# A change to a kernel

A Trainium2 kernel in raw Bass. Each change is traced through the code before it is run; then its result is given, and at the end why.

## The inputs

From the reference program:

~~~python
kernel_name = 'mk_decoder_preln_d4_seqx_r4_be1b2a'
~~~

The reference program's inputs, by name, type and shape:

~~~text
x: float32 [4, 512, 256]
ctx_1024: float32 [4, 64, 256]
fside_BxS2_0: float32 [4, 64]
mask_BxS2_bf1: bool [4, 64]
mask_BxS2_bk0: bool [4, 64]
L0_attn_in_proj_w: float32 [128, 256]
L0_attn_log_decay: float32 [64]
L0_attn_frequency: float32 [64]
L0_attn_coupling: float32 [4, 16, 16]
L0_attn_out_proj_w: float32 [256, 128]
L0_attn_gate_w: float32 [256, 256]
L0_attn_gate_b: float32 [256]
L0_attn_n1_g: float32 [256]
L0_attn_n1_b: float32 [256]
L0_attn_n2_g: float32 [256]
L0_attn_n2_b: float32 [256]
L0_attn_mlp_w1: float32 [1024, 256]
L0_attn_mlp_b1: float32 [1024]
L0_attn_mlp_w2: float32 [256, 1024]
L0_attn_mlp_b2: float32 [256]
L0_xattn_wq: float32 [256, 256]
L0_xattn_bq: float32 [256]
L0_xattn_wk: float32 [256, 256]
L0_xattn_bk: float32 [256]
L0_xattn_wv: float32 [256, 256]
L0_xattn_bv: float32 [256]
L0_xattn_wo: float32 [256, 256]
L0_xattn_bo: float32 [256]
L0_ffn_ln1_g: float32 [256]
L0_ffn_ln1_b: float32 [256]
L0_ffn_w1: float32 [1024, 256]
L0_ffn_b1: float32 [1024]
L0_ffn_ln2_g: float32 [1024]
L0_ffn_ln2_b: float32 [1024]
L0_ffn_w2: float32 [256, 1024]
L0_ffn_b2: float32 [256]
L1_attn_Wq: float32 [256, 128]
L1_attn_bq: float32 [128]
L1_attn_Wk: float32 [256, 128]
L1_attn_bk: float32 [128]
L1_attn_Wv: float32 [256, 128]
L1_attn_bv: float32 [128]
L1_attn_Wg: float32 [256, 128]
L1_attn_bg: float32 [128]
L1_attn_Wo: float32 [128, 256]
L1_attn_bo: float32 [256]
L1_attn_gamma: float32 [256]
L1_attn_beta: float32 [256]
L1_xattn_ln_m_g: float32 [256]
L1_xattn_ln_m_b: float32 [256]
L1_xattn_ln_l_g: float32 [256]
L1_xattn_ln_l_b: float32 [256]
L1_xattn_Wq: float32 [256, 1024]
L1_xattn_Wkv: float32 [256, 2048]
L1_xattn_Wout: float32 [1024, 256]
L1_ffn_Wq: float32 [256, 512]
L1_ffn_bq: float32 [512]
L1_ffn_bn_gamma: float32 [64]
L1_ffn_bn_beta: float32 [64]
L1_ffn_sub_key0: float32 [32, 32]
L1_ffn_sub_key1: float32 [32, 32]
L1_ffn_expert_down: float32 [256, 256]
L1_ffn_expert_up: float32 [256, 256]
L2_attn_Wq: float32 [256, 256]
L2_attn_bq: float32 [256]
L2_attn_Wk: float32 [256, 256]
L2_attn_bk: float32 [256]
L2_attn_Wv: float32 [256, 256]
L2_attn_bv: float32 [256]
L2_attn_Wo: float32 [256, 256]
L2_attn_bo: float32 [256]
L2_attn_attn_scale: float32 [1]
L2_xattn_ln_x_g: float32 [256]
L2_xattn_ln_x_b: float32 [256]
L2_xattn_ln_l_g: float32 [256]
L2_xattn_ln_l_b: float32 [256]
L2_xattn_qn_g: float32 [64]
L2_xattn_kn_g: float32 [64]
L2_xattn_Wq: float32 [256, 1024]
L2_xattn_Wkv: float32 [256, 2048]
L2_xattn_Wout: float32 [1024, 256]
L2_xattn_bout: float32 [256]
L2_ffn_router_w: float32 [8, 256]
L2_ffn_w1: float32 [256, 3072]
L2_ffn_w2: float32 [3072, 256]
L3_attn_w_q: float32 [256, 256]
L3_attn_w_k: float32 [256, 256]
L3_attn_w_v: float32 [256, 256]
L3_attn_w_o: float32 [256, 256]
L3_attn_b_o: float32 [256]
L3_attn_rel_k: float32 [257, 16]
L3_attn_rel_v: float32 [257, 16]
L3_xattn_ln_x_w: float32 [256]
L3_xattn_ln_x_b: float32 [256]
L3_xattn_ln_l_w: float32 [256]
L3_xattn_ln_l_b: float32 [256]
L3_xattn_Wq: float32 [256, 512]
L3_xattn_Wkv: float32 [256, 1024]
L3_xattn_q_scale: float32 [64]
L3_xattn_k_scale: float32 [64]
L3_xattn_Wo: float32 [512, 256]
L3_xattn_ln_o_w: float32 [256]
L3_xattn_ln_o_b: float32 [256]
L3_ffn_Wg: float32 [8, 256]
L3_ffn_W1: float32 [8, 512, 256]
L3_ffn_b1: float32 [8, 512]
L3_ffn_W2: float32 [8, 512, 256]
L3_ffn_b2: float32 [8, 512]
L3_ffn_W3: float32 [8, 256, 512]
L3_ffn_b3: float32 [8, 256]
~~~

## The kernel

This version passes the check below. Parts that the changes do not touch are left out, as marked.

~~~python
from contextlib import ExitStack, contextmanager
import numpy as np
import concourse.bass as bass
from concourse import mybir
F32 = mybir.dt.float32
ALU = mybir.AluOpType
ACT = mybir.ActivationFunctionType
AX = mybir.AxisListType
P = 128
D = 256
KC = D // P
B = 4
T = 512
TT = T // P
NT = B * TT
EPS = 1e-5
FIRST, LAST = 0, 12
@contextmanager
def signals(nc, *names):
    with ExitStack() as st:
        sems = [st.enter_context(nc.semaphore(n)) for n in names]
        yield sems
        for s in sems:
            nc.gpsimd.sem_clear(s)
        nc.all_engine_barrier()
class Order:
    def __init__(self, eng, sem):
        self.eng, self.sem, self.n = eng, sem, 0
    def mark(self, ins):
        self.n += 1
        ins.then_inc(self.sem, 1)
        return self.n
    def wait(self):
        if self.n:
            self.eng.wait_ge(self.sem, self.n)
    def do(self, ins):
        self.mark(ins)
        self.wait()
# ... lines 39 to 44 left out
        sb = self.sb
        self.x = sb("x_res", [P, NT, D])
        self.ident = sb("ident", [P, P])
        self.ones = sb("ones", [P, P])
        self.half = sb("neg_half", [P, 64])
        self.zeros = sb("zero_rows", [P, D])
        self.vecs = sb("feature_vectors", [P, dram["vecs"].shape[1]])
        self.ps = ctx.enter_context(nc.psum_tensor("psum_banks", [P, 8, 512], F32))
# ... lines 53 to 65 left out
        self.stage_rows = ()
# ... lines 67 to 71 left out
    def row(self, n):
        a, b = self.slots_r[n]
        return self.rows[:, a - self.first_row:b - self.first_row]
    def weight(self, name, ctx):
        src = self.dram[name]
        return Loaded(self.sb("w_" + name, list(src.shape), ctx, src.dtype), src)
    const = weight
    def load(self, sp, what, late=False):
# ... lines 80 to 83 left out
    def wait_weights(self, sp, late=False):
        sp.wait_ge(self.weights_loaded[late], 16 * self.loads[late])
    def sb(self, name, shape, ctx=None, dtype=F32):
        self.used[name] = n = self.used.get(name, 0) + 1
        name = name if n == 1 else f"{name}_{n}"
        return (ctx or self.ctx).enter_context(self.nc.sbuf_tensor(name, shape, dtype))
class Loaded:
    def __init__(self, dst, src):
        self.dst, self.src = dst, src
# ... lines 93 to 96 left out
    def __init__(self, k, ctx, sems, name, twice=True, gain=None, offset=None, tiles=TT, rows=P, eps=EPS, eps2=EPS):
        (self.s_stats, self.s_aggr, self.s_rstd, self.s_normed, self.s_turned, self.s_ready, self.s_pool) = sems
        self.k, self.twice, self.gain, self.offset, self.tiles, self.rows = k, twice, gain, offset, tiles, rows
        self.eps, self.eps2 = eps, eps2
        self.stat = k.sb(name + "_stat", [P, tiles, 6], ctx)
        self.mv = k.sb(name + "_mv", [P, tiles, 2], ctx)
        self.rs = k.sb(name + "_rstd", [P, 4, tiles], ctx)
# ... lines 104 to 117 left out
        rs, var = self.rs, self.mv[0:r, :, 1]
# ... lines 119 to 130 left out
    def pe(self, pe, src, banks, chunks=KC):
# ... lines 132 to 138 left out
    def act(self, act, dst, banks, chunks=KC):
# ... lines 140 to 152 left out
def norm_all(k, st, twice=True, gain=None, offset=None, rows=None, once=None, load=(), later=()):
    nc = k.nc
    xT = k.sb("batches_normed_T", [P, KC, B * T], st)
# ... lines 156 to 158 left out
        rows = k.sb("batches_normed", [P, NT, D], ts) if rows is None else rows
        stat = k.sb("norm_stat", [P, NT, 6], ts)
        mv = k.sb("norm_mv", [P, NT, 2], ts)
        rs = k.sb("norm_rstd", [P, 4, NT], ts)
        with nc.Block() as block:
            @block.sync
            def _(sp):
                k.load(sp, [*k.stage_rows, *load])
                k.load(sp, later, late=True)
                k.wait_weights(sp)
# ... lines 169 to 237 left out
        xT = norm_all(k, st, gain=k.vec("L0_ffn_ln1_g"), offset=k.vec("L0_ffn_ln1_b"), load=(w1, w2))
# ... lines 239 to 259 left out
            def _(pe):
                pe.wait_ge(abs_summed, 2)
                pe.matmul(k.ps[:, 0, 0:2], k.ones[:, :], asum[:, :], start=True, stop=True).then_inc(summed, 1)
# ... lines 263 to 305 left out
                def _(pool):
                    o = Order(pool, s_pool)
                    for t in range(TT):
                        pool.wait_ge(s_aggr, t + 1)
                        o.do(pool.tensor_scalar(rs[:, 0, t:t + 1], mv[:, t, 1:2], EPS, 1.0, ALU.add, ALU.mult))
                        pool.tensor_tensor(rs[:, 1, t:t + 1], rs[:, 0, t:t + 1], k.half[:, 0:1],
                                           ALU.pow).then_inc(s_rstd, 1)
# ... lines 313 to 365 left out
        xT = norm_all(k, st, gain=k.vec("L0_attn_n1_g"), offset=k.vec("L0_attn_n1_b"), once=once,
                      load=(w_in, w_out, coup, gate, w1, w2, count))
# ... lines 368 to 405 left out
            def _(pe):
                for i in range(2):
                    pe.matmul(k.ps[:, i, 0:D], coup[:, 0, i * P:(i + 1) * P], w_out[:, 0, :], start=True,
                              stop=True).then_inc(coupled, 1)
# ... lines 410 to 458 left out
                def _(pool):
                    n2.pool(pool)
# ... lines 461 to 507 left out
class Product:
    def __init__(self, dst, pairs, rows, n, add=None, mult=None, row=None, stats=None):
        self.dst, self.pairs, self.rows, self.n, self.stats = dst, pairs, rows, n, stats
        self.add, self.mult, self.row = add, mult, row
def project(k, products, batch=None):
# ... lines 513 to 559 left out
    def __init__(self, halves, scores, chunks, mask=None):
        self.halves = halves
        self.scores = scores
# ... lines 563 to 565 left out
    def __init__(self, rows, parts, store=None):
        self.rows, self.parts = rows, parts
        self.store = store
def attend(k, items, heads, ahead=()):
# ... lines 570 to 585 left out
        tot = k.sb("exp_sum", [P, 4], st)
        inv = k.sb("inv_sum", [P, 4], st)
# ... lines 588 to 680 left out
            def _(pool):
                for j in range(N):
                    pool.wait_ge(inverted, j + 1)
                    w = prob[:, j % PB, 0:sum(items[j].halves)]
                    pool.tensor_scalar(w, w, inv[:, j % 4:j % 4 + 1], 1.0, ALU.mult, ALU.mult).then_inc(shared, 1)
# ... lines 686 to 715 left out
def output_projection(k, b, o, wo, width, bias_row=None, gain_row=None, offset_row=None, oT=None, before=None):
# ... lines 717 to 722 left out
        stat = k.sb("out_stat", [P, TT, 6], st)
        mv = k.sb("out_mv", [P, TT, 2], st)
        rs = k.sb("out_rstd", [P, 2, TT], st)
# ... lines 726 to 746 left out
            def _(act):
                for c in range(0 if given else C):
                    act.wait_ge(turned, c + 1)
                    act.copy(oT[:, c, :], k.ps[:, c % 4, :]).then_inc(moved, 1)
# ... lines 751 to 788 left out
                def _(pool):
                    pool.wait_ge(aggr, TT)
                    pool.tensor_scalar(rs[:, 0, :], mv[:, :, 1], EPS, 1.0, ALU.add, ALU.mult).then_inc(shifted, 1)
                    pool.wait_ge(shifted, 1)
                    pool.tensor_tensor(rs[:, 1, :], rs[:, 0, :], k.half[:, 0:TT], ALU.pow).then_inc(rstd, 1)
def l0_xattn(k):
    nc = k.nc
    NK = 64
    with ExitStack() as st:
        wq, wk, wv, wo = (k.weight("L0_xattn_" + n, st) for n in ("wq", "wk", "wv", "wo"))
# ... lines 799 to 801 left out
        xT = norm_all(k, st, twice=False,
                      load=(wq, wk, wv, wo, ctxT, mask8, logw))
        kT = k.sb("keys_T", [P, KC, B, NK], st)
# ... lines 805 to 807 left out
            def _(dve):
                for i in range(2):
                    dve.tensor_copy(ctx2[:, :, :, i, :], ctxT[:, :, :].rearrange("p c (b n) -> p c b n", b=B))\
                        .then_inc(doubled, 1)
        v = k.sb("values", [2 * NK, B, D], st)
# ... lines 813 to 819 left out
            def _(dve):
                dve.tensor_scalar(logw[:, 0, :], logw[:, 0, :], 1e-20, 2.0 ** 20, ALU.add,
                                  ALU.mult).then_inc(shifted, 1)
                dve.wait_ge(logged, 1)
                dve.tensor_scalar(logw[:, 0, :], logw[:, 0, :], -20 * float(np.log(2.0)), None,
                                  ALU.add).then_inc(shifted, 1)
            @block.scalar
            def _(act):
                act.wait_ge(shifted, 1)
                act.activation(logw[:, 0, :], logw[:, 0, :], ACT.Ln).then_inc(logged, 1)
        qT = k.sb("queries_T", [P, KC, T], st)
        km = k.sb("keys_by_head", [P, B, 16, NK], st)
        vb = k.sb("values_in_pairs", [P, B, 8, 32], st)
        o = k.sb("attended", [P, TT, D], st)
# ... lines 834 to 836 left out
        tot = k.sb("exp_sum", [P, 4, 8], st)
        inv = k.sb("inv_sum", [P, 4, 8], st)
        with signals(nc, "zeroed", "spread") as (zeroed, spread), nc.Block() as block:
            @block.gpsimd
            def _(pool):
                pool.memset(vb[:, :, :, :], 0.0).then_inc(zeroed, 1)
# ... lines 843 to 907 left out
                def _(pool):
                    for i in range(N):
                        pool.wait_ge(maxed, i + 1)
                        pool.tensor_tensor(prob[:, i % 3, :, :], prob[:, i % 3, :, :],
                                           mx[:, i % 4, :].unsqueeze(2).to_broadcast([P, 8, NK]),
                                           ALU.subtract).then_inc(below, 1)
# ... lines 914 to 944 left out
def l2_attn(k):
    nc = k.nc
    GR, HG, W = 4, 4, 512
    PER = GR * TT
    ITEMS, NG = B * PER, B * GR
    SLOTS = ITEMS + 11
    with ExitStack() as st:
        wq, wk, wv, wo = (k.weight(n, st) for n in ("L2_padded_Wq", "L2_padded_Wk", "L2_attn_Wv", "L2_padded_Wo"))
        block_mask = k.const("block_mask", st)
        spread = k.const("spread_sums", st)
        bq, bk, scale = k.vec("L2_padded_bq"), k.vec("L2_padded_bk"), k.vec("L2_scale")
        bv, bo = k.row("L2_attn_bv"), k.row("L2_attn_bo")
        stat = k.sb("token_stat", [P, TT, 6], st)
        mv = k.sb("token_mv", [P, TT, 2], st)
        rs = k.sb("token_rstd", [P, 2, TT], st)
        xr = k.sb("batch_normed", [P, TT, D], st)
        xT = k.sb("batch_normed_T", [P, KC, T], st)
        qT = k.sb("queries_T", [P, 2, GR, T], st)
        kT = k.sb("keys_T", [P, 2, GR, T], st)
# ... lines 964 to 968 left out
        inv = k.sb("inv_sum", [P, 2, T], st)
        oT = k.sb("attended_T", [P, GR, T], st)
        ps = k.ps
# ... lines 972 to 1004 left out
            def _(sp):
                for w in (wq, wk, wv, wo, block_mask, spread, *k.stage_rows):
                    whole = tuple(slice(None) for _ in w.src.shape)
                    sp.dma_start(w.dst[whole], w.src[whole]).then_inc(loaded, 16)
# ... lines 1009 to 1216 left out
                def batch_stats(b, t):
                    dve.bn_stats(stat[:, t, :], x(b, t)).then_inc(stats, 1)
# ... lines 1219 to 1224 left out
                def batch_scale(b, t):
                    dve.wait_ge(aggr, TT * (b + 1))
                    dve.wait_ge(rstd, b + 1)
                    if b:
                        dve.wait_ge(x_turned, KC * b)
                    dve.tensor_scalar(xr[:, t, :], x(b, t), mv[:, t, 0:1], rs[:, 1, t:t + 1], ALU.subtract,
                                      ALU.mult).then_inc(normed, 1)
# ... lines 1232 to 1305 left out
    pairs, a = H // 2, H // 8
    if a == 2:
        values = [0, 1, 2, 3, 4, 5, 8, 9, 12, 13]
        outs = [16, 17, 20, 21, 24, 25, 28, 29]
        turns = [26, 27]
        stats, spread, shift = 16, 21, 10
    else:
        values = [0, 1, 2, 3, 4]
        outs = [5, 8, 9, 12]
        turns = [14, 15]
        stats, spread, shift = 5, 10, 3
    return values, outs, turns, stats, spread, shift
def latent_attention(k, pre, H, names, unit=None, mask=None, bias_row=None, gain_row=None, offset_row=None):
    nc = k.nc
    NC = 64
# ... lines 1321 to 1323 left out
    PAIRS = W // P
# ... lines 1325 to 1334 left out
        wq, wkv, wo = (k.weight(pre + n, st) for n in ("Wq", "Wkv", w_out))
# ... lines 1336 to 1338 left out
        xT = k.sb("batch_normed_T", [P, KC, T], st)
        xr = k.sb("batch_normed", [P, TT, D], st)
        qT = k.sb("queries_T", [P, 2, PAIRS, T], st)
        kT = k.sb("keys_T", [P, PAIRS, NC + T + NC], st)
        v = k.sb("values", [P, TT, W], st)
# ... lines 1344 to 1349 left out
        tot = k.sb("exp_sum", [P, 4, 2], st)
        inv = k.sb("inv_sum", [P, 4, 2], st)
        stat = k.sb("batch_stat", [P, TT, 6], st)
        mv = k.sb("batch_mv", [P, TT, 2], st)
        rs = k.sb("batch_rstd", [P, 2, TT], st)
# ... lines 1355 to 1793 left out
                def batch_stats(b, t):
                    dve.bn_stats(stat[:, t, :], x(b, t)).then_inc(stats, 1)
# ... lines 1796 to 1799 left out
                def batch_scale(b, t):
                    if t == 0:
                        dve.wait_ge(rstd, b + 1)
                        if b:
                            dve.wait_ge(norm_turned, KC * b)
                    dve.tensor_scalar(xr[:, t, :], x(b, t), mv[:, t, 0:1], rs[:, 1, t:t + 1], ALU.subtract,
                                      ALU.mult).then_inc(normed, 1)
# ... lines 1807 to 1966 left out
def l1_attn(k):
    nc = k.nc
    C = 16
    NCH = T // C
# ... lines 1971 to 1973 left out
        ws = {n: k.weight("L1_attn_" + n, st) for n in ("Wq", "Wk", "Wv", "Wg", "Wo")}
        mask8 = k.const("head_mask8", st)
        diag = k.const("chunk_diagonal", st)
        rows = k.sb("batches_normed", [P, NT, D], st)
        xT = norm_all(k, st, twice=False, rows=rows,
                      load=[*ws.values(), mask8, diag])
        q = k.sb("queries_decayed", [P, 2, NCH, C], st)
        kT = k.sb("keys_T", [P, NCH, C], st)
        g = k.sb("gates_T", [P, NCH, C], st)
        v = k.sb("values", [P, TT, P], st)
# ... lines 1984 to 1994 left out
            def _(pool):
                pool.memset(zero[:, :], 0.0).then_inc(zeroed, 1)
                pool.memset(state[:, 0, :], 0.0).then_inc(zeroed, 1)
# ... lines 1998 to 2013 left out
                def _(act):
                    act.activation(g[:, :, :], g[:, :, :], ACT.Sigmoid).then_inc(gated, 1)
                    act.wait_ge(turned, 1)
                    act.copy(kdt[:, :, :], k.ps[:, 3, :].rearrange("p (t s) -> p t s", t=TT)).then_inc(moved, 1)
                    act.wait_ge(outed, 1)
                    act.copy(oT[:, 0, :], k.ps[:, 2, :]).then_inc(moved, 1)
                @block.gpsimd
                def _(pool):
                    for t in range(TT):
                        pool.tensor_tensor(vm[:, t, :, :], v[:, t, :].unsqueeze(1).to_broadcast([P, PER, P]),
                                           mask8[:, :].unsqueeze(2).to_broadcast([P, PER, P]),
                                           ALU.mult).then_inc(spread, 1)
# ... lines 2026 to 2121 left out
def l1_ffn(k):
    nc = k.nc
    NG, KEYS, QC, HEADS, LOW = 16, 32, 4, 8, 8
    ps = k.ps
    with ExitStack() as st:
        wq, down, up = (k.weight(n, st) for n in ("L1_ffn_Wq", "L1_ffn_expert_down", "L1_ffn_expert_up"))
        keys = k.weight("L1_sub_keys", st)
# ... lines 2129 to 2131 left out
        stat = k.sb("token_stat", [P, NT, 6], st)
        mv = k.sb("token_mv", [P, NT, 2], st)
        rs = k.sb("token_rstd", [P, 2, NT], st)
        xr = k.sb("batch_normed", [P, 2, TT, D], st)
        xT = k.sb("batches_normed_T", [P, KC, B * T], st)
        q = k.sb("queries_T", [P, QC, B * T], st)
# ... lines 2138 to 2145 left out
        inv = k.sb("query_inverse", [P, NT, NG], st)
# ... lines 2147 to 2151 left out
        tot = k.sb("key_sums", [P, 2, 2, NG], st)
        both = k.sb("pair_inverse", [P, 2, HEADS], st)
        low = k.sb("near_weights", [P, 2, HEADS, LOW], st)
        high = k.sb("far_weights", [P, 2, HEADS, KEYS - LOW], st)
        far = k.sb("far_columns", [P, 2, P], st)
        pairs = k.sb("pair_weights", [P, 2, HEADS, D], st)
# ... lines 2158 to 2160 left out
        with signals(nc, "loaded", "stats", "aggr", "shift", "rstd", "normed", "x_turned", "x_moved", "q_projected",
# ... lines 2162 to 2175 left out
            def _(sp):
                for w in (wq, keys, pair_mean, group4, down, up):
                    whole = tuple(slice(None) for _ in w.src.shape)
                    sp.dma_start(w.dst[whole], w.src[whole]).then_inc(loaded, 16)
            LOADS = 16 * 6
            @block.tensor
            def _(pe):
                def turn(b):
# ... lines 2184 to 2191 left out
                def queries(b, first, last):
# ... lines 2193 to 2217 left out
                def scores(t):
# ... lines 2219 to 2244 left out
                def outputs(t):
# ... lines 2246 to 2290 left out
            def _(act):
# ... lines 2292 to 2295 left out
                def move_queries(b, first, last):
                    for c in range(first, last):
                        act.wait_ge(q_projected, QC * b + c + 1)
                        act.activation(q[:, c, b * T:(b + 1) * T], ps[:, 2 + c, :], ACT.Identity, bias=bq[:, c:c + 1],
                                       scale=1.0).then_inc(q_made, 1)
# ... lines 2301 to 2321 left out
                def exps(t):
# ... lines 2323 to 2328 left out
                    for g in range(NG):
                        ins = act.activation(e[:, t % 3, g, :], s[:, t % 2, g, 0:KEYS], ACT.Exp,
                                             scale=inv[:, t, g:g + 1])
# ... lines 2332 to 2409 left out
            def _(dve):
                def batch_stats(b):
                    for t in range(TT * b, TT * b + TT):
                        dve.bn_stats(stat[:, t, :], x(t)).then_inc(stats, 1)
                    dve.wait_ge(stats, TT * (b + 1))
                    for t in range(TT * b, TT * b + TT):
                        dve.bn_aggr(mv[:, t, :], stat[:, t, :]).then_inc(aggr, 1)
                def batch_scale(b):
# ... lines 2418 to 2440 left out
                def share(t):
# ... lines 2442 to 2471 left out
                def weigh(t):
                    dve.wait_ge(pairs_summed, t + 1)
                    dve.wait_ge(gelued, KC * (t // TT + 1))
                    if t >= 2:
                        dve.wait_ge(made, t - 1)
                    dve.tensor_tensor(wt[:, t % 2, :, :], ps[:, 2 + t % 2, 0:D].rearrange("p (c n) -> p c n", c=KC),
                                      gel[:, :, t * P:(t + 1) * P], ALU.mult).then_inc(weighted, 1)
                def add(t):
                    dve.wait_ge(made, t + 1)
                    dve.tensor_tensor(x(t), x(t), ps[:, 4 + t % 2, 0:D], ALU.add).then_inc(added, 1)
# ... lines 2482 to 2485 left out
                dve.wait_ge(loaded, LOADS)
                dve.tensor_tensor(k2[:, :], keys[:, 0, :], keys[:, 0, :], ALU.mult).then_inc(keys_squared, 1)
# ... lines 2488 to 2495 left out
                dve.tensor_scalar(k_diag[:, :], k.ident[:, :], k_norm[:, 1:2], None, ALU.mult).then_inc(keys_spread, 1)
                query_stats(0)
                dve.wait_ge(keys_turned, 1)
                dve.tensor_tensor(keys[:, 0, :], keys[:, 0, :], ps[:, 7, 0:P], ALU.mult).then_inc(keys_unit, 1)
# ... lines 2500 to 2503 left out
                dve.bn_aggr(q_mv[:, :], q_stat[:, :, :].rearrange("p a s -> p (a s)")).then_inc(aggregated, 1)
# ... lines 2505 to 2510 left out
                dve.wait_ge(spread, 1)
                dve.tensor_tensor(col[:, 4:5], ps[:, 7, 0:1], col[:, 1:2], ALU.add).then_inc(deviated, 1)
                dve.wait_ge(inverted, 1)
# ... lines 2514 to 2525 left out
                for n in range(NT + 2):
                    if n < NT:
# ... lines 2528 to 2530 left out
                    if n < NT:
                        mark(n)
                        share(n)
                    if n % TT == 2 and n // TT + 1 < B:
                        floor_squares(n // TT + 1)
                    if 1 <= n <= NT:
                        weigh(n - 1)
# ... lines 2538 to 2618 stand in the diff
SORTED = (2 * GT * P + E * (P - 1)) // P
CHUNK = 4
def sparse_experts(k, router_name, from_sigmoid, up_name, down_name, turn, bias=None):
    nc = k.nc
    UP = 1024 if bias is not None else 512
# ... lines 2624 to 2628 left out
    chunk_of = [(c, i) for c, (_, count) in enumerate(chunks) for i in range(count)]
    RX, RY = 3, 4
    U32 = mybir.dt.uint32
    with ExitStack() as st:
# ... lines 2633 to 2635 left out
        before = k.const("before_token", st)
        lower = k.const("before_expert", st)
        starts = k.const("tile_starts", st)
        rows = k.sb("normed", [P, NT, D], st)
        xT = k.sb("group_normed_T", [P, KC, GT * P], st)
        xs = xT[:, :, :].rearrange("p c n -> p (c n)").rearrange("p (r j d) -> p r j d", r=2, j=CHUNK)
        stat = k.sb("token_stat", [P, NT, 6], st)
        mv = k.sb("batch_mv", [P, NT, 2], st)
        rs = k.sb("batch_rstd", [P, 2, NT], st)
        row = k.sb("gate_row", [P, NT, 14], st)
# ... lines 2646 to 2649 left out
        tot = k.sb("gate_total", [P, 2, NT], st)
# ... lines 2651 to 2669 left out
        ps = k.ps
        scores = [ps[:, 4 + g, 0:GT * E].rearrange("p (t e) -> p t e", t=GT) for g in range(GROUPS)]
        ranks = [ps[:, 6 + g, 0:(GT + 1) * E].rearrange("p (t e) -> p t e", t=GT + 1) for g in range(GROUPS)]
        flat_mask = [mask[:, g, :, :].rearrange("p t e -> p (t e)") for g in range(GROUPS)]
        with signals(nc, "stats", "aggr", "shift", "rstd", "normed", "turned", "ready", "scored", "rowed", "picked",
# ... lines 2675 to 2688 left out
            def _(sp):
# ... lines 2690 to 2697 left out
                def load_sorted(c):
                    first, count = chunks[c]
# ... lines 2700 to 2753 left out
            def _(pe):
                def normed_turned(g):
                    for half in range(GT // 4):
                        pe.wait_ge(normed, GT * g + 4 * half + 4)
                        for c in range(KC):
                            bank = KC * half + c
# ... lines 2760 to 2794 left out
                at = {}
# ... lines 2796 to 2844 left out
            def _(act):
                for g in range(GROUPS):
                    for half in range(GT // 4):
                        for c in range(KC):
                            bank = KC * half + c
# ... lines 2850 to 2887 left out
            def _(dve):
# ... lines 2889 to 2912 left out
                def weigh(g):
# ... lines 2914 to 3006 left out
                def make_rows(n):
                    dve.wait_ge(down, n + 1)
                    if n >= RY:
                        dve.wait_ge(stored[n % RY], 16 * (n // RY))
                    src = ps[:, 6, 0:D]
                    if bias is None:
                        dve.tensor_copy(y[:, n % RY, :], src).then_inc(rows_made, 1)
                    else:
                        dve.tensor_tensor(y[:, n % RY, :], src, bias[:, 1024:1024 + (E - 1) * 1280 + D][
                            :, bass.ds(bias_of[n], D)], ALU.add).then_inc(rows_made, 1)
                def combine(g, j):
                    t = GT * g + j
                    dve.wait_ge(fetched[j], 32 * (GROUPS * turn + g + 1))
# ... lines 3020 to 3024 left out
                dve.wait_ge(weights_in, 16 * (2 + len(k.stage_rows)))
# ... lines 3026 to 3034 left out
                dve.wait_ge(combined, NT)
# ... lines 3036 to 3053 left out
VECS = ["L1_attn_bq", "L1_attn_bk", "L1_attn_bg", "L1_ffn_bq", "L1_bn_gamma2", "L1_bn_beta2", "L0_xattn_bq", "L0_xattn_bk", "L2_padded_bq", "L2_padded_bk", "L2_scale", "L2_query_gain", "L2_xattn_kn_g2",
        "L3_query_gain", "L3_xattn_k_scale2"] + [
    p + n for p, ns in (("L1_xattn_", ("ln_l_g", "ln_l_b", "ln_m_g", "ln_m_b")),
                        ("L2_xattn_", ("ln_l_g", "ln_l_b", "ln_x_g", "ln_x_b")),
                        ("L3_xattn_", ("ln_l_w", "ln_l_b", "ln_x_w", "ln_x_b"))) for n in ns] + [
        "L0_freq", "L0_decay", "re_im_sign", "half_pi", "L0_attn_n1_g", "L0_attn_n1_b", "L0_attn_n2_g",
        "L0_attn_n2_b", "L0_attn_mlp_b1",
        "L0_ffn_ln1_g", "L0_ffn_ln1_b", "L0_ffn_ln2_g", "L0_ffn_ln2_b"]
ROWS = ["L0_attn_gate_b", "L0_attn_mlp_b2", "L0_xattn_bv", "L0_xattn_bo", "L0_ffn_b1", "L0_ffn_b2", "L1_attn_bv",
# ... lines 3063 to 3069 stand in the diff
           "L0_attn_mlp_w1": "T", "L0_attn_mlp_w2": "T", "L3_ffn_Wg": "T", "L3_experts_up": "", "L1_ffn_Wq": "", "L1_ffn_expert_down": "T", "L1_ffn_expert_up": "", "L1_sub_keys": "",
           **{"L1_attn_" + n: "" for n in ("Wq", "Wk", "Wv", "Wg", "Wo")},
           **{"L3_attn_" + n: "T" for n in ("w_q", "w_k", "w_v", "w_o")},
           "ctx_T": "", "L0_side": "", "mask_bf1": "", "mask_bk0": "",
           **{"L0_xattn_" + n: "" for n in ("wq", "wk", "wv", "wo")},
           "L2_attn_Wv": "T", "L2_padded_Wq": "", "L2_padded_Wk": "", "L2_padded_Wo": "",
           **{p + n: "" for p, o in (("L1_xattn_", "Wout"), ("L2_xattn_", "Wout"), ("L3_xattn_", "Wo"))
              for n in ("Wq", "Wkv", o)}}
def program(nc, dram, slots_v, slots_r):
    with ExitStack() as ctx:
        k = Core(nc, ctx, dram)
        k.slots_v, k.slots_r = slots_v, slots_r
        with signals(nc, "in_loaded", "consts_set") as (loaded, consts), nc.Block() as block:
            @block.sync
            def _(sp):
                sp.dma_start(k.x[:, :, :], dram["x"]).then_inc(loaded, 16)
                sp.dma_start(k.vecs[:, :], dram["vecs"]).then_inc(loaded, 16)
                sp.dma_start(k.ident[:, :], dram["ident"]).then_inc(loaded, 16)
                sp.wait_ge(loaded, 48)
            @block.gpsimd
            def _(pool):
                pool.memset(k.ones[:, :], 1.0).then_inc(consts, 1)
                pool.memset(k.half[:, :], -0.5).then_inc(consts, 1)
                pool.memset(k.zeros[:, :], 0.0).then_inc(consts, 1)
                pool.wait_ge(consts, 3)
        with signals(nc, "folded") as (folded,), nc.Block() as block:
            @block.vector
            def _(dve):
                for name, c in (("L2_query_gain", 64 ** -0.5), ("L3_query_gain", 8.0)):
                    dve.tensor_scalar(k.vec(name), k.vec(name), c, None, ALU.mult).then_inc(folded, 1)
            @block.sync
            def _(sp):
                for g in range(GROUPS):
                    for n in range(0, SORTED, 8):
                        some = min(8, SORTED - n)
                        sp.dma_start(k.sorted_x[g][n * P:(n + some) * P, :].rearrange("(n p) d -> p n d", p=P),
                                     k.zeros[:, :].unsqueeze(1).to_broadcast([P, some, D])).then_inc(k.filled, 16)
# ... lines 3107 to 3110 left out
        with signals(nc, "out_stored") as (stored,), nc.Block() as block:
            @block.sync
            def _(sp):
                sp.dma_start(dram["out"], k.x[:, :, :]).then_inc(stored, 16)
                sp.wait_ge(stored, 16)
def words_of_bools(m):
    return np.broadcast_to(np.repeat(m.view(np.uint8).reshape(1, -1), 4, axis=1).view(np.int32), (P, m.size))
def lay_out(a, arrays):
# ... lines 3119 to 3155 left out
    arrays["block_mask"] = np.where(hidden, f(-1e30), f(0))
    a["L2_scale"] = np.broadcast_to(a["L2_attn_attn_scale"], (P,))
# ... lines 3158 to 3161 left out
    arrays["chunk_diagonal"] = np.eye(T // 16, dtype=f)
    arrays["pair_mean"] = np.tile(np.eye(64, dtype=f) * f(0.5), (2, 2))
    arrays["group_of_32"] = np.repeat(np.eye(4, dtype=f), 32, axis=0)
    sk = np.zeros((P, P), f)
    for i in range(4):
        sk[32 * i:32 * i + 32, 32 * i:32 * i + 32] = a["L1_ffn_sub_key%d" % (i % 2)].T
    a["L1_sub_keys"] = sk
# ... lines 3169 to 3176 stand in the diff
    arrays["before_expert"] = np.ascontiguousarray(np.broadcast_to(earlier.reshape(1, -1), (P, E * E))).astype(f)
    arrays["tile_starts"] = (P * np.arange(SORTED, dtype=f))[None]
    edges = [256 * n for n in range(5)] + [1024 + 512 * n for n in range(1, 5)]
    up, down = np.zeros((E, D, 512), f), np.zeros((E, 512, D), f)
    for n in range(E):
# ... lines 3182 to 3184 left out
    a["L2_experts_up"] = up.transpose(1, 0, 2).reshape(D, -1)
    arrays["L2_experts_down"] = np.ascontiguousarray(
        down.reshape(E, 2, 2, P, D).transpose(3, 1, 0, 2, 4).reshape(P, 2, -1))
    up = np.stack([a["L3_ffn_W1"], a["L3_ffn_W2"]], axis=1)
    a["L3_experts_up"] = up.transpose(3, 0, 1, 2).reshape(D, -1)
    arrays["L3_experts_down"] = np.ascontiguousarray(
        a["L3_ffn_W3"].reshape(E, D, 4, P).transpose(3, 0, 2, 1).reshape(P, 1, -1))
    a["L3_ffn_bias"] = np.concatenate([a["L3_ffn_b1"], a["L3_ffn_b2"], a["L3_ffn_b3"]], axis=1)
def kernel(**inputs):
# ... lines 3194 to 3197 left out
    arrays = {"x": np.ascontiguousarray(a["x"].reshape(NT, P, D).transpose(1, 0, 2))}
    lay_out(a, arrays)
    slots_v, slots_r, at = {}, {}, 0
# ... lines 3201 to 3204 left out
    at = 0
# ... lines 3206 to 3213 left out
        arrays[n] = np.ascontiguousarray(w.reshape(w.shape[0] // P, P, w.shape[1]).transpose(1, 0, 2))
    dram = {n: nc.dram_tensor("in_" + n, v.shape, mybir.dt.from_np(v.dtype), kind="ExternalInput").ap()
            for n, v in arrays.items()}
    dram["out"] = nc.dram_tensor("out_x", (P, NT, D), F32, kind="ExternalOutput").ap()
# ... lines 3218 to 3221 left out
~~~

## The check

Each version is built for the chip and then run in the instruction-level simulator with its race detector on. The run must end, and the outputs must be finite and agree with the reference within bounds. A version can fail by a data race, a semaphore race, a deadlock, NaN or inf, wrong values, a read of memory that it has not written, or a refusal by the build. The simulator fills memory that was never written with NaN and refuses most reads of bytes that still belong to an earlier tile. The race detector takes semaphore waits and drains, with what follows from them, as order. Queue order serves between TensorE's matmuls and transposes, except in the row-tile case below; on another engine it does not order a compute instruction's write after an earlier compute instruction's read, whatever the distance. It also counts as data races, when nothing orders them, two engines on one PSUM bank and 32-partition quadrant, reads included; two matmuls from different row tiles of one tiling mode into one bank and quadrant; and two Pool instructions in which different Q7 cores both read or both write the same 16 partitions, the cores being counted from each operand's start partition. A wait on an engine's compute instruction covers its earlier compute instructions. Most reads of SBUF or PSUM bytes last written under another tensor's name are refused, padding included.

## Change 1, to the kernel above

~~~diff
--- before.py
+++ after.py
@@ -2538,81 +2538,266 @@
                 dve.wait_ge(added, NT)
 def l3_attn(k):
     nc = k.nc
-    S = B
+    S, RING, BANKS = B, 8, 3
+    pairs = [(s, t) for n in range(S) for s, t in
+             [(m, n) for m in range(n)] + [(n, m) for m in range(n)] + [(n, n)]]
+    units = [(kind, s, c) for s in range(S) for kind in ("turn", "query", "key") for c in range(KC)] + [
+        ("value", s, c) for s in range(S) for c in range(KC)]
+    at = {u: i for i, u in enumerate(units)}
+    ps = k.ps
     with ExitStack() as st:
-        ws = {n: k.weight("L3_attn_" + n, st) for n in ("w_q", "w_k", "w_v", "w_o")}
-        rk, rv = k.const("rel_k_rows", st), k.const("rel_v_rows", st)
-        xT = norm_all(k, st, twice=False,
-                      load=[*ws.values(), rk, rv])
-        qkv = [k.sb(n, [P, S, TT, D], st) for n in ("queries", "keys", "values")]
-        out = k.sb("attended", [P, S, TT, D], st)
-        with nc.Fori(0, B) as b:
-            project(k, [Product(dst[:, bass.ds(b, 1), t, :].rearrange("p o d -> p (o d)"),
-                                [(k.xnT[:, i, t * P:(t + 1) * P], ws[n][:, i, :]) for i in range(KC)], P, D)
-                        for n, dst in zip(("w_q", "w_k", "w_v"), qkv) for t in range(TT)], batch=(xT, b))
-        qq = k.sb("queries_tile", [P, S, D], st)
-        kk = k.sb("keys_relative", [P, 2, S, D], st)
-        vv = k.sb("values_relative", [P, 2, S, D], st)
-        prod = k.sb("products", [P, 2, S, D], st)
-        sc = k.sb("scores", [P, S * S, 16], st)
-        red = k.sb("reduced", [P, 3, S * S], st)
-        with nc.Fori(0, TT) as j, signals(nc, "keyed", "valued", "multiplied", "weighted", "order", "exped",
-                                          "below", "stored") as (
-                keyed, valued, multiplied, weighted, order, exped, below, stored), nc.Block() as block:
-            q, kt, v = (w[:, :, bass.ds(j, 1), :].rearrange("p s o d -> p s (o d)") for w in qkv)
+        wq, wk, wv, wo = (k.weight("L3_attn_" + n, st) for n in ("w_q", "w_k", "w_v", "w_o"))
+        rk, rv = k.const("rel_k_columns", st), k.const("rel_v_columns", st)
+        head_rows = k.const("head_rows", st)
+        head_spread = k.const("head_spread", st)
+        bo = k.row("L3_attn_b_o")
+        stat = k.sb("token_stat", [P, NT, 6], st)
+        mv = k.sb("token_mv", [P, NT, 2], st)
+        rs = k.sb("token_rstd", [P, 2, NT], st)
+        xr = k.sb("normed", [P, 2, TT, D], st)
+        xT = k.sb("normed_T", [P, S, KC, T], st)
+        qT, kT, vT = (k.sb(n, [P, S, KC, T], st) for n in ("queries_T", "keys_T", "values_T"))
+        qk = k.sb("products", [P, 3, KC, T], st)
+        sc = k.sb("scores_T", [P, S, T], st)
+        high = k.sb("highest", [P, S, 16], st)
+        er = k.sb("exps", [P, S, T], st)
+        tot = k.sb("sums", [P, S, 2, 16], st)
+        e = k.sb("shares_T", [P, S, T], st)
+        av = k.sb("weighted_values", [P, RING, KC, T], st)
+        o = k.sb("attended_pairs_T", [P, 8, KC, T], st)
+        items = [(sp, t, i) for sp in range(2) for t in range(S) for i in range(2)]
+        def real(w, t):
+            return w[:, t, :].rearrange("p (g h) -> p g h", h=32)[:, :, 0:16]
+        with signals(nc, "loaded", "stats", "aggr", "shift", "rstd", "normed", "unit_made", "unit_moved",
+                     "multiplied", "scored", "scores_moved", "scores_turned", "maxed", "below", "exped", "totalled",
+                     "inverted", "padded", "shared", "shares_turned", "shares_moved", "spread", "weighted", "summed", "made", "biased", "added") as (
+                loaded, stats, aggr, shift, rstd, normed, unit_made, unit_moved, multiplied, scored, scores_moved,
+                scores_turned, maxed, below, exped, totalled, inverted, padded, shared, shares_turned, shares_moved,
+                spread, weighted, summed, made, biased, added), \
+                nc.Block() as block:
+            @block.sync
+            def _(sp):
+                for w in (wq, wk, wv, rk, rv, head_rows, head_spread, wo, *k.stage_rows):
+                    whole = tuple(slice(None) for _ in w.src.shape)
+                    sp.dma_start(w.dst[whole], w.src[whole]).then_inc(loaded, 16)
+            LOADS = 16 * (8 + len(k.stage_rows))
+            @block.tensor
+            def _(pe):
+                def unit(kind, s, c):
+                    u = at[kind, s, c]
+                    bank = ps[:, 4 + u % 4, :]
+                    if u >= 4:
+                        pe.wait_ge(unit_moved, u - 3)
+                    if kind == "turn":
+                        pe.wait_ge(normed, TT * (s + 1))
+                        for t in range(TT):
+                            last = pe.transpose(bank[:, t * P:(t + 1) * P], xr[:, s % 2, t, c * P:(c + 1) * P],
+                                                k.ident[:, :])
+                    else:
+                        pe.wait_ge(unit_moved, at["turn", s, KC - 1] + 1)
+                        w = {"query": wq, "key": wk, "value": wv}[kind]
+                        for i in range(KC):
+                            last = pe.matmul(bank, w[:, i, c * P:(c + 1) * P], xT[:, s, i, :], start=i == 0,
+                                             stop=i == KC - 1)
+                    last.then_inc(unit_made, 1)
+                def scores(n):
+                    s, t = pairs[n]
+                    pe.wait_ge(multiplied, n + 1)
+                    for c in range(KC):
+                        last = pe.matmul(ps[32 * s:32 * s + 32, t, :], head_rows[:, c, :], qk[:, n % 3, c, :],
+                                         start=c == 0, stop=c == KC - 1)
+                    last.then_inc(scored, 1)
+                def turn_scores(t):
+                    pe.wait_ge(scores_moved, t + 1)
+                    for j in range(TT):
+                        last = pe.transpose(ps[:, t, j * P:(j + 1) * P], sc[:, t, j * P:(j + 1) * P], k.ident[:, :])
+                    last.then_inc(scores_turned, 1)
+                def turn_shares(t):
+                    pe.wait_ge(shared, t + 1)
+                    for j in range(TT):
+                        last = pe.transpose(ps[:, t, j * P:(j + 1) * P], er[:, t, j * P:(j + 1) * P], k.ident[:, :])
+                    last.then_inc(shares_turned, 1)
+                def spread_two(sp, t):
+                    first = 8 * sp + 2 * t
+                    pe.wait_ge(shares_moved, t + 1)
+                    for n in (first, first + 1):
+                        if n >= BANKS:
+                            pe.wait_ge(weighted, n - BANKS + 1)
+                        else:
+                            pe.wait_ge(shares_moved, S)
+                            pe.wait_ge(unit_moved, len(units))
+                    for c in range(KC):
+                        for i in range(2):
+                            r = slice(32 * (2 * sp + i), 32 * (2 * sp + i) + 32)
+                            last = pe.matmul(ps[:, 2 * ((first + i) % BANKS) + c, :], head_spread[r, c, :], e[r, t, :],
+                                             start=True, stop=True)
+                            if c == KC - 1:
+                                last.then_inc(spread, 1)
+                def outputs(s):
+                    sp, i = s // 2, s % 2
+                    pe.wait_ge(summed, 4 * sp + 2 + i + 1)
+                    for h in range(2):
+                        if s:
+                            pe.wait_ge(added, 2 * (s - 1) + h + 1)
+                        for t in (2 * h, 2 * h + 1):
+                            for j in range(2):
+                                for c in range(KC):
+                                    last = pe.matmul(ps[:, 6 + h, t % 2 * D:(t % 2 + 1) * D],
+                                                     o[:, 4 * sp + 2 * j + i, c, t * P:(t + 1) * P], wo[:, c, :],
+                                                     start=j == 0 and c == 0, stop=j == 1 and c == KC - 1)
+                        last.then_inc(made, 1)
+                unit("turn", 0, 0)
+                unit("turn", 0, 1)
+                pe.wait_ge(loaded, LOADS)
+                n = 0
+                for s in range(S):
+                    for kind in ("query", "key"):
+                        for c in range(KC):
+                            unit(kind, s, c)
+                    if s + 1 < S:
+                        for c in range(KC):
+                            unit("turn", s + 1, c)
+                    while s and n < s * s:
+                        scores(n)
+                        n += 1
+                for i, (s, c) in enumerate((s, c) for s in range(S) for c in range(KC)):
+                    if n < len(pairs):
+                        scores(n)
+                        n += 1
+                    unit("value", s, c)
+                for t in range(S):
+                    turn_scores(t)
+                for t in range(S):
+                    turn_shares(t)
+                for sp in range(2):
+                    for t in range(S):
+                        if sp and t >= 2:
+                            outputs(t - 2)
+                        spread_two(sp, t)
+                outputs(2)
+                outputs(3)
+            @block.scalar
+            def _(act):
+                dst = {"turn": xT, "query": qT, "key": kT, "value": vT}
+                def move(u):
+                    kind, s, c = units[u]
+                    act.wait_ge(unit_made, u + 1)
+                    act.copy(dst[kind][:, s, c, :], ps[:, 4 + u % 4, :]).then_inc(unit_moved, 1)
+                for u in range(len(units)):
+                    move(u)
+                act.wait_ge(scored, len(pairs))
+                for t in range(S):
+                    act.copy(sc[:, t, :], ps[:, t, :]).then_inc(scores_moved, 1)
+                for t in range(S):
+                    act.wait_ge(below, t + 1)
+                    act.activation(real(er, t), real(er, t), ACT.Exp, scale=0.25).then_inc(exped, 1)
+                for t in range(S):
+                    act.wait_ge(shares_turned, t + 1)
+                    act.copy(e[:, t, :], ps[:, t, :]).then_inc(shares_moved, 1)
             @block.gpsimd
             def _(pool):
                 for s in range(S):
-                    if s >= 2:
-                        pool.wait_ge(multiplied, s - 1)
-                    pool.tensor_tensor(kk[:, s % 2, :, :], kt, rk[:, S - 1 - s:2 * S - 1 - s, :],
-                                       ALU.add).then_inc(keyed, 1)
+                    n = slice(TT * s, TT * s + TT)
+                    pool.wait_ge(aggr, TT * (s + 1))
+                    pool.tensor_scalar(rs[:, 0, n], mv[:, n, 1], EPS, 1.0, ALU.add, ALU.mult).then_inc(shift, 1)
+                    pool.wait_ge(shift, s + 1)
+                    pool.tensor_tensor(rs[:, 1, n], rs[:, 0, n], k.half[:, 0:TT], ALU.pow).then_inc(rstd, 1)
+                pool.memset(er[:, :, :], 0.0).then_inc(padded, 1)
+                pool.wait_ge(loaded, LOADS)
                 for s in range(S):
-                    if s >= 2:
-                        pool.wait_ge(weighted, s - 1)
-                    pool.tensor_tensor(vv[:, s % 2, :, :], v, rv[:, S - 1 - s:2 * S - 1 - s, :],
-                                       ALU.add).then_inc(valued, 1)
-            @block.scalar
-            def _(act):
-                act.wait_ge(below, 1)
-                act.activation(sc[:, :, :], sc[:, :, :], ACT.Exp, scale=0.25).then_inc(exped, 1)
+                    pool.wait_ge(normed, TT * (s + 1))
+                    for h in range(2):
+                        rows = k.x[:, TT * s + 2 * h:TT * s + 2 * h + 2, :]
+                        pool.tensor_tensor(rows, rows, bo.unsqueeze(1).to_broadcast([P, 2, D]), ALU.add).then_inc(
+                            biased, 1)
+                for z in range(8):
+                    sp, tp, i = z // 4, z // 2 % 2, z % 2
+                    n = 8 * sp + 4 * tp + i
+                    pool.wait_ge(weighted, n + 3)
+                    pool.tensor_tensor(o[:, z, :, :], av[:, n % RING, :, :], av[:, (n + 2) % RING, :, :],
+                                       ALU.add).then_inc(summed, 1)
             @block.vector
             def _(dve):
-                o = Order(dve, order)
-                o.do(dve.tensor_copy(qq[:, :, :], q))
-                for s in range(S):
-                    dve.wait_ge(keyed, s + 1)
-                    dve.tensor_tensor(prod[:, s % 2, :, :], kk[:, s % 2, :, :],
-                                      qq[:, s, :].unsqueeze(1).to_broadcast([P, S, D]),
-                                      ALU.mult).then_inc(multiplied, 1)
-                    dve.wait_ge(multiplied, s + 1)
-                    o.do(dve.reduce_sum(sc[:, S * s:S * s + S, :], prod[:, s % 2, :, :].rearrange(
-                        "p t (h d) -> p t h d", d=16), AX.X))
-                o.do(dve.tensor_reduce(red[:, 0, :], sc[:, :, :], AX.X, ALU.max))
-                dve.tensor_tensor(sc[:, :, :], sc[:, :, :],
-                                  red[:, 0, :].unsqueeze(2).to_broadcast([P, S * S, 16]),
-                                  ALU.subtract).then_inc(below, 1)
-                dve.wait_ge(exped, 1)
-                o.do(dve.reduce_sum(red[:, 1, :], sc[:, :, :], AX.X))
-                o.do(dve.reciprocal(red[:, 2, :], red[:, 1, :]))
-                o.do(dve.tensor_tensor(sc[:, :, :], sc[:, :, :],
-                                       red[:, 2, :].unsqueeze(2).to_broadcast([P, S * S, 16]), ALU.mult))
-                for s in range(S):
-                    dve.wait_ge(valued, s + 1)
-                    dve.tensor_tensor(prod[:, s % 2, :, :].rearrange("p t (h d) -> p (t h) d", d=16),
-                                      vv[:, s % 2, :, :].rearrange("p t (h d) -> p (t h) d", d=16),
-                                      sc[:, S * s:S * s + S, :].rearrange("p t h -> p (t h)").unsqueeze(2)
-                                      .to_broadcast([P, S * 16, 16]), ALU.mult).then_inc(weighted, 1)
-                    dve.wait_ge(weighted, s + 1)
-                    dve.reduce_sum(out[:, s, bass.ds(j, 1), :].rearrange("p o d -> p (o d)"),
-                                   prod[:, s % 2, :, :].rearrange("p t d -> p d t"), AX.X).then_inc(stored, 1)
-        with nc.Fori(0, B) as b:
-            with signals(nc, "picked") as (picked,), nc.Block() as block:
-                @block.vector
-                def _(dve):
-                    dve.tensor_copy(k.xn[:, :, :], out[:, bass.ds(b, 1), :, :].rearrange("p o t d -> p (o t) d"))\
-                        .then_inc(picked, 1)
-            output_projection(k, b, k.xn, ws["w_o"], D, bias_row=k.row("L3_attn_b_o"))
+                def batch_stats(s):
+                    for t in range(TT * s, TT * s + TT):
+                        dve.bn_stats(stat[:, t, :], k.x[:, t, :]).then_inc(stats, 1)
+                    dve.wait_ge(stats, TT * (s + 1))
+                    for t in range(TT * s, TT * s + TT):
+                        dve.bn_aggr(mv[:, t, :], stat[:, t, :]).then_inc(aggr, 1)
+                def batch_scale(s):
+                    dve.wait_ge(aggr, TT * (s + 1))
+                    dve.wait_ge(rstd, s + 1)
+                    if s >= 2:
+                        dve.wait_ge(unit_made, at["turn", s - 2, KC - 1] + 1)
+                    for t in range(TT * s, TT * s + TT):
+                        dve.tensor_scalar(xr[:, s % 2, t % TT, :], k.x[:, t, :], mv[:, t, 0:1], rs[:, 1, t:t + 1], ALU.subtract,
+                                          ALU.mult).then_inc(normed, 1)
+                def multiply(n):
+                    s, t = pairs[n]
+                    dve.wait_ge(unit_moved, at["key", max(s, t), KC - 1] + 1)
+                    if n >= 3:
+                        dve.wait_ge(scored, n - 2)
+                    dve.scalar_tensor_tensor(out=qk[:, n % 3, :, :], in0=kT[:, t, :, :],
+                                             scalar=rk[:, s - t + S - 1:s - t + S], in1=qT[:, s, :, :], op0=ALU.add,
+                                             op1=ALU.mult).then_inc(multiplied, 1)
+                def weigh(n):
+                    sp, t, i = items[n]
+                    s = 2 * sp + i
+                    dve.wait_ge(spread, n + 1)
+                    if n >= RING:
+                        dve.wait_ge(summed, 2 * ((n - RING) // 4) + i + 1)
+                    dve.scalar_tensor_tensor(out=av[:, n % RING, :, :], in0=vT[:, t, :, :],
+                                             scalar=rv[:, s - t + S - 1:s - t + S],
+                                             in1=ps[:, 2 * (n % BANKS):2 * (n % BANKS) + 2, :], op0=ALU.add,
+                                             op1=ALU.mult).then_inc(weighted, 1)
+                def add(s, h):
+                    dve.wait_ge(made, 2 * s + h + 1)
+                    dve.wait_ge(biased, 2 * s + h + 1)
+                    rows = k.x[:, TT * s + 2 * h:TT * s + 2 * h + 2, :].rearrange("p t d -> p (t d)")
+                    dve.tensor_tensor(rows, rows, ps[:, 6 + h, :], ALU.add).then_inc(added, 1)
+                batch_stats(0)
+                batch_stats(1)
+                batch_scale(0)
+                batch_stats(2)
+                batch_scale(1)
+                batch_stats(3)
+                batch_scale(2)
+                batch_scale(3)
+                dve.wait_ge(loaded, LOADS)
+                for n in range(len(pairs)):
+                    multiply(n)
+                dve.wait_ge(padded, 1)
+                def below_max(t):
+                    dve.wait_ge(scores_turned, t + 1)
+                    dve.tensor_reduce(high[:, t, :], real(ps, t), AX.X, ALU.max).then_inc(maxed, 1)
+                    dve.wait_ge(maxed, t + 1)
+                    dve.tensor_tensor(real(er, t), real(ps, t), high[:, t, :].unsqueeze(2).to_broadcast([P, 16, 16]),
+                                      ALU.subtract).then_inc(below, 1)
+                def share(t):
+                    dve.wait_ge(exped, t + 1)
+                    dve.reduce_sum(tot[:, t, 0, :], real(er, t), AX.X).then_inc(totalled, 1)
+                    dve.wait_ge(totalled, t + 1)
+                    dve.reciprocal(tot[:, t, 1, :], tot[:, t, 0, :]).then_inc(inverted, 1)
+                    dve.wait_ge(inverted, t + 1)
+                    dve.tensor_tensor(real(er, t), real(er, t), tot[:, t, 1, :].unsqueeze(2).to_broadcast([P, 16, 16]),
+                                      ALU.mult).then_inc(shared, 1)
+                for t in range(S + 1):
+                    if t < S:
+                        below_max(t)
+                    if t:
+                        share(t - 1)
+                for n in range(16):
+                    weigh(n)
+                    if n == 13:
+                        add(0, 0)
+                        add(0, 1)
+                    if n == 15:
+                        add(1, 0)
+                        add(1, 1)
+                for s in (2, 3):
+                    for h in range(2):
+                        add(s, h)
+                dve.wait_ge(added, 2 * S)
 E = 8
 GROUPS = 2
 GT = NT // GROUPS
@@ -3063,7 +3248,7 @@
         "L1_attn_bo", "L1_attn_gamma", "L1_attn_beta", "L2_attn_bv", "L2_attn_bo", "L2_xattn_bout", "L3_attn_b_o",
         "L3_xattn_ln_o_w", "L3_xattn_ln_o_b", "L3_ffn_bias"]
 STAGE_ROWS = [("L0_attn_", True), ("L0_xattn_", True), ("L0_ffn_", True), ("L1_attn_", True), ("L1_xattn_", False),
-              ("L1_ffn_", False), ("L2_attn_", False), ("L2_xattn_", False), ("L2_ffn_", False), ("L3_attn_", True),
+              ("L1_ffn_", False), ("L2_attn_", False), ("L2_xattn_", False), ("L2_ffn_", False), ("L3_attn_", False),
               ("L3_xattn_", False), ("L3_ffn_", False)]
 WEIGHTS = {"L0_ffn_w1": "T", "L0_ffn_w2": "T", "L2_ffn_router_w": "T", "L2_experts_up": "",
            "L0_in": "", "L0_attn_out_proj_w": "T", "L0_coupling": "", "L0_attn_gate_w": "T",
@@ -3169,8 +3354,10 @@
     a["L1_bn_gamma2"] = np.tile(a["L1_ffn_bn_gamma"], 2)
     a["L1_bn_beta2"] = np.tile(a["L1_ffn_bn_beta"], 2)
     for n in ("rel_k", "rel_v"):
-        rel = np.tile(a["L3_attn_" + n][128 - 3:128 + 4][::-1], (1, 16))
-        arrays[n + "_rows"] = np.ascontiguousarray(np.broadcast_to(rel[None], (P, 7, D)))
+        arrays[n + "_columns"] = np.ascontiguousarray(np.tile(a["L3_attn_" + n][128 - 3:128 + 4], (1, 8)).T)
+    spread = np.repeat(np.eye(16, 32, dtype=f), 16, axis=0).reshape(KC, P, 32)
+    arrays["head_rows"] = np.ascontiguousarray(spread.transpose(1, 0, 2))
+    arrays["head_spread"] = np.tile(spread.transpose(2, 0, 1), (4, 1, 1))
     arrays["counting"] = np.ascontiguousarray(np.broadcast_to(np.arange(T, dtype=f)[None], (P, T)))
     arrays["before_token"] = (np.arange(P)[:, None] < np.arange(P)[None, :]).astype(f)
     earlier = np.arange(E)[None, :] < np.arange(E)[:, None]
~~~

### Trace

1. Hunks, in order.
- `l3_attn` is rewritten. The `Fori` loops, `norm_all`, `project` and `output_projection` calls go, and one block on five engines with 27 semaphores replaces them. PSUM banks: units 4..7, scores and turned shares 0..3, spread 0..5, outputs 6..7. New buffers include `qk` (3 slots), `av` (8 slots), `o` (8 slots) and `xr` (2 slots).
- `STAGE_ROWS`: the `L3_attn_` flag changes from True to False.
- `lay_out`: `rel_*_rows` becomes `rel_*_columns` [128,7], and `head_rows` [128,2,32] and `head_spread` [128,2,128] are added.

2. Do the constants match the old arithmetic? Old index: rows reversed, `rk[:, S-1-s+t]`, so unreversed 6-(3-s+t) = 3+s-t. New: `rk[:, s - t + S - 1:...]` = 3+s-t. Equal. Tiling 16 values by 8 and transposing gives partition p the value p%16, which fits the (h d) layout with d=16. `spread` is (256,32) reshaped to (2,128,32), so feature c*128+p maps to head (c*128+p)//16, and columns 16..31 are zero. Both derived shapes follow. The eight loads plus stage rows equal `LOADS`.

3. Space, in bytes per partition. Weights 8192; head constants 1280; rel columns 56; statistics 640; `xr` 8192; `xT` 16384; q/k/v 49152; `qk` 12288; `sc`, `er`, `e` 24576; `high` and `tot` 768; `av` and `o` 65536. Sum 187064. Printed resident tensors: 16384+512+512+256+1024 = 18688. Together 205752, against about 208 KiB, leaving about 7,100. The one bias row takes 1024. `VECS` has 40 names; at an assumed 120 columns that is 480. About 5.4 KiB would remain. Unprinted `Core` lines could hold more, and what the False flag does is also not printed; `L2_attn_` and `L1_ffn_`, which likewise own their norm buffers, have False. No overrun follows from the printed lines.

4. Norm. DVE `bn_aggr` waits `stats` at TT*(s+1); Pool waits `aggr` 4,8,12,16, then `shift`, then gives `rstd`. `batch_scale(2)` reuses `xr` slot 0 and waits `unit_made` 2; `batch_scale(3)` waits 8, both turns of s=1. Can that starve? PE reaches turn(1) after query and key of s=0, needing only `loaded`, `normed` 8 and ACT's moves. No cycle.

5. Units. The `units` list per s is turn 2, query 2, key 2, and values follow at 24..31. PE issues turn(0), query(0), key(0), turn(1), ..., the same order. For u=4, `unit_moved` 1 releases bank 4; for u=31, 28 releases bank 7. ACT moves in this order without other waits. Query u=2 waits `unit_moved` 2, so `xT` is there.

6. Scores interleaving. `pairs` has 1+3+5+7 = 16 entries. At s=1 PE issues score 0 after turn(2), which needs `normed` 12 from `batch_scale(2)`, ahead of any multiply. At s=2 turn(3) needs `normed` 16, then scores 1..3; at s=3 scores 4..8; the value loop gives 9..15. `multiply(3)` waits `scored` 1 before overwriting slot 0; `multiply(15)` waits 13 (scores 0..12), which covers slot 0's last read, score 12. Its operands: key of max(s,t) moved, and query precedes key. No deadlock, and every quadrant 32s of every bank t gets written before `act.copy(sc...)` waits `scored` 16.

7. Does an accumulation clear harm a neighbour? Each score group starts in its own bank and 32-partition quadrant and finishes its two matmuls together. The Trainium skill's PSUM page says `first_mm` clears only the bits of the bank over the written quadrants, not data, so the other quadrants survive. In `outputs` two groups share a bank but run one after the other; the first group's data remains.

8. Softmax. `turn_scores(t)` waits `scores_moved` t+1 and rewrites bank t while ACT reads another bank. After turning, columns are j*128+32*s+h, so `real` picks g = 4j+s and 16 heads; the old code also reduced over the 16 heads. DVE waits `scores_turned`, then `maxed`; ACT waits `below`; DVE waits `exped`, `totalled`, `inverted`. `er` is written whole by `pool.memset(er[:, :, :], 0.0)` and DVE waits `padded`, so the pad columns that PE transposes are zeros. `turn_shares(t)` waits `shared` t+1, which comes after DVE's last read of bank t.

9. Spread: are different row tiles put in one bank unordered? n=0 (rows 0..31) uses banks 0,1 and n=1 (rows 32..63) banks 2,3, concurrently but apart. n=2 takes 4,5 after all units moved. n=3 returns to banks 0,1 from another row tile: `pe.wait_ge(weighted, 1)`, and weigh(0) itself waited `spread` 1. n=8 waits 6, and item 5 used the same banks 4,5. n=15 waits 13. The increments sit on c=1 in order n, n+1. The tensor engine page has matmuls completing in program order and row tiles at 0/32/64/96, so base 96 for s=3 is a listed position. Banks 0..3 also wait `shares_moved` 4.

10. Ring. n=8 overwrites item 0, read by z=0: waits `summed` 1. n=11 overwrites item 3, read by z=1: waits 2. n=15 overwrites item 7, read by z=3: 2*1+1+1 = 4. Pool z waits `weighted` n+3 where it reads n and n+2; z=7 has n=13 and waits 16. `outputs(s)` waits `summed` for z=4sp+2+i, the second of its pair.

11. The tail ordering. PE: spread 10,11; outputs(0); spread 12,13; outputs(1); spread 14,15; outputs(2); outputs(3). outputs(1) waits `added` 1, issued by DVE after weigh(13), which needs spread 14 from an earlier PE item. weigh(14) needs outputs(1) past, whose h=1 waits `added` 2, already ahead in DVE's queue. outputs(2) waits `added` 3, after weigh(15). Every wait points backwards.

12. Residual and operands. Pool's bias add to `k.x` waits `normed` of that s, after DVE's statistics and scaling reads; DVE's add waits `biased` 2s+h+1. `weigh` has one PSUM input, `ps[:, 2*..:+2, :]`, with `vT` and a [P,1] SBUF scalar. `vT` has no own wait, but `spread` follows PE's wait on `unit_moved` 32. Pool touches only SBUF, always from partition 0. Each semaphore is raised by one engine, and `loaded` is only awaited at its total.

13. Weighing. No fault was found in the printed lines. The riskiest access is spread item 3 entering bank 0 from a new row tile, closed by `pe.wait_ge(weighted, n - BANKS + 1)`. The remaining doubt is SBUF room, with roughly 5.4 KiB left against unprinted allocations, and builder rules for the new calls. The forecast is a pass.

Verdict before the run: it passes the check (chance of passing: 82 in 100).

### Result

The version passed the check. It also gave the right result on a Trainium2 chip.

## Why change 1 passed

A near version deadlocked:

~~~text
DeadlockException: Deadlock detected!
simulate(): machine quiescent with 42 timeline(s) still parked — deadlock:
  core 0 I-27964: parked on SemWait { wait: SyncWait { sync_type: semaphore, id: 255, ant_name: Some("added"), wait_mode: sem_ge_imm, wait_value: Some(1), wait_reg: None }, receive_overhead_ns: 29 }
  core 0 I-28151: parked on SemWait { wait: SyncWait { sync_type: semaphore, id: 166, ant_name: Some("weighted"), wait_mode: sem_ge_imm, wait_value: Some(15), wait_reg: None }, receive_overhead_ns: 35 }
[cut]
~~~

From that version to this one (the hunks that bear on the fault; 6 others are left out):

~~~diff
--- before.py
+++ after.py
@@ -2652,9 +2666,12 @@
                         n += 1
                     unit("value", s, c)
+                for t in range(S):
+                    turn_scores(t)
+                for t in range(S):
+                    turn_shares(t)
                 for sp in range(2):
                     for t in range(S):
-                        if sp and t == 2:
-                            outputs(0)
-                            outputs(1)
+                        if sp and t >= 2:
+                            outputs(t - 2)
                         spread_two(sp, t)
                 outputs(2)
@@ -2741,28 +2767,27 @@
                 for n in range(len(pairs)):
                     multiply(n)
-                dve.wait_ge(scored, len(pairs))
-                for i in range(2):
-                    dve.tensor_copy(high[:, i, :], ps[:, 2 * i, :]).then_inc(maxed, 1)
-                for i in range(2):
-                    dve.wait_ge(maxed, i + 1)
-                    dve.tensor_tensor(high[:, i, :], high[:, i, :], ps[:, 2 * i + 1, :], ALU.max).then_inc(maxed, 1)
-                dve.wait_ge(maxed, 4)
-                dve.tensor_tensor(high[:, 2, :], high[:, 0, :], high[:, 1, :], ALU.max).then_inc(top_found, 1)
-                dve.wait_ge(top_found, 1)
-                for t in range(S):
-                    dve.tensor_tensor(e[:, t, :], ps[:, t, :], high[:, 2, :], ALU.subtract).then_inc(below, 1)
-                for i in range(2):
-                    dve.wait_ge(exped, 2 * i + 2)
-                    dve.tensor_tensor(tot[:, i, :], e[:, 2 * i, :], e[:, 2 * i + 1, :], ALU.add).then_inc(totalled, 1)
-                dve.wait_ge(totalled, 2)
-                dve.tensor_tensor(tot[:, 2, :], tot[:, 0, :], tot[:, 1, :], ALU.add).then_inc(totalled, 1)
-                dve.wait_ge(totalled, 3)
-                dve.reciprocal(inv[:, :], tot[:, 2, :]).then_inc(inverted, 1)
-                dve.wait_ge(inverted, 1)
-                for t in range(S):
-                    dve.tensor_tensor(e[:, t, :], e[:, t, :], inv[:, :], ALU.mult).then_inc(shared, 1)
+                dve.wait_ge(padded, 1)
+                def below_max(t):
+                    dve.wait_ge(scores_turned, t + 1)
+                    dve.tensor_reduce(high[:, t, :], real(ps, t), AX.X, ALU.max).then_inc(maxed, 1)
+                    dve.wait_ge(maxed, t + 1)
+                    dve.tensor_tensor(real(er, t), real(ps, t), high[:, t, :].unsqueeze(2).to_broadcast([P, 16, 16]),
+                                      ALU.subtract).then_inc(below, 1)
+                def share(t):
+                    dve.wait_ge(exped, t + 1)
+                    dve.reduce_sum(tot[:, t, 0, :], real(er, t), AX.X).then_inc(totalled, 1)
+                    dve.wait_ge(totalled, t + 1)
+                    dve.reciprocal(tot[:, t, 1, :], tot[:, t, 0, :]).then_inc(inverted, 1)
+                    dve.wait_ge(inverted, t + 1)
+                    dve.tensor_tensor(real(er, t), real(er, t), tot[:, t, 1, :].unsqueeze(2).to_broadcast([P, 16, 16]),
+                                      ALU.mult).then_inc(shared, 1)
+                for t in range(S + 1):
+                    if t < S:
+                        below_max(t)
+                    if t:
+                        share(t - 1)
                 for n in range(16):
                     weigh(n)
-                    if n == 14:
+                    if n == 13:
                         add(0, 0)
                         add(0, 1)
~~~

The easiest place to break was the late loop between TensorE and VectorE. `outputs(1)` waits `added` 1 (its h=0) and 2 (h=1), and those two increments come only from `add(0, 0)` and `add(0, 1)` on VectorE.

In the near version, `outputs(0)` and `outputs(1)` both stood before `spread_two(1, 2)`, and `add(0, 0)` stood after `weigh(14)`. TensorE therefore stopped at `added` 1 with only 12 spread items issued. `weigh(12)` needs `spread` 13, which lies behind that wait, so VectorE could not reach the add. The message fits: a wait on `added` 1, and a wait on `weighted` 15, which is Pool's z=6 (n = 8 + 4, plus 3). The VectorE wait is likely among the cut lines.

In this version `outputs(t - 2)` puts `outputs(0)` before items 12 and 13, and `outputs(1)` after them. `if n == 13:` lets `add(0, 0)` and `add(0, 1)` follow `weigh(13)`, which needs `spread` 14, already issued. Both edits are needed by the code: with the add still after `weigh(14)`, `spread` 15 would sit behind `outputs(1)` (not run).

The rule comes from the code's waits and each engine's instruction order; the printed message lines show TensorE's wait in the cycle and Pool's wait behind it.

The trace in hindsight. Step 11 decided it: it lists the TensorE order, places `add(0, h)` after weigh(13), and finds `spread` 14 issued before outputs(1); the near version's message shows this is where the cycle lay. Step 13 named spread item 3 as the riskiest access and closed it soundly, but the tail ordering was the tighter place. Step 3 rested on an assumed 120 vector columns and unprinted `Core` lines, and left the False flag open; the pass settles that the build found room and that the flag did no harm to this check. The builder rules step 13 left open are settled too.

To carry over. When a ring of partial results and an in-place accumulation run between two engines in both directions, list each engine's program order around the tail and check that every wait's producer stands ahead of any wait that depends on it, moving both sides together.
